# A change to a kernel

A Trainium2 kernel in Tile for eight cores. Each change is traced through the code before it is run; then its result is given, and at the end why.

## The reference

~~~python
import numpy as np
import jax
import jax.numpy as jnp
def _softmax(x, axis=-1):
    return jax.nn.softmax(x, axis=axis)
def _gelu(x):
    return jax.nn.gelu(x, approximate=True)
def _silu(x):
    return jax.nn.silu(x)
def _sigmoid(x):
    return jax.nn.sigmoid(x)
def _layernorm(x, axis=-1, eps=1e-05):
    m = jnp.mean(x, axis=axis, keepdims=True)
    v = jnp.var(x, axis=axis, keepdims=True)
    return (x - m) / jnp.sqrt(v + eps)
def _scatter_add(tgt, idx, src, axis=0):
    return tgt.at[idx].add(src)
def _segment_sum(src, seg, n):
    return jax.ops.segment_sum(src, seg, n)
kernel_name = 'mk_adj_preln_d1_adj_r2_0e4020'
def setup_float32(seed: int=0):
    np.random.seed(seed)
    _w = jnp.asarray
    def _rec_inputs():
        import jax
        import jax.numpy as jnp
        _gk = jax.random.key(0)
        x = -0.000929 + 1 * jax.random.normal(jax.random.fold_in(_gk, 1), (8192, 128), jnp.float32)
        _a = jax.random.bernoulli(jax.random.fold_in(_gk, 2), 0.000976562, (8192, 8192))
        _a = jnp.logical_or(_a, jnp.swapaxes(_a, -1, -2))
        _a = jnp.logical_or(_a, jnp.eye(8192, dtype=bool))
        _af = _a.astype(jnp.float32)
        adj = _af
        return (x, adj)
    x, adj = _rec_inputs()
    def _L0_gnn_setup():
        import jax, jax.numpy as jnp
        import numpy as np
        ALPHA = 0.2
        NEG_INF = -9000000000000000.0
        LN_EPS = 1e-05
        N = 2048
        IN_F = 128
        OUT_F = 128
        HEADS = 4
        HEAD_DIM = OUT_F // HEADS
        EDGE_PROB = 0.02
        key = jax.random.key(0)
        kx, ka, kw, kav = jax.random.split(key, 4)
        x = jax.random.normal(kx, (N, IN_F), dtype=jnp.float32)
        adj = jax.random.bernoulli(ka, EDGE_PROB, (N, N)).astype(jnp.float32)
        adj = jnp.maximum(adj, jnp.eye(N, dtype=jnp.float32))
        def xavier(k, shape, gain=1.414):
            fan_in, fan_out = (shape[0], shape[1])
            bound = gain * np.sqrt(6.0 / (fan_in + fan_out))
            return jax.random.uniform(k, shape, jnp.float32, -bound, bound)
        W = xavier(kw, (IN_F, OUT_F))
        a = xavier(kav, (2 * HEAD_DIM, 1))
        gamma = jnp.ones((OUT_F,), dtype=jnp.float32)
        beta = jnp.zeros((OUT_F,), dtype=jnp.float32)
        return {'x': x, 'adj': adj, 'W': W, 'a': a, 'gamma': gamma, 'beta': beta}
    _L0_gnn_all = _L0_gnn_setup()
    _L0_gnn_in = {k: v for k, v in _L0_gnn_all.items() if k in ('W', 'a', 'gamma', 'beta')}
    del _L0_gnn_all
    return {'x': x, 'adj': adj, 'L0_gnn_W': _L0_gnn_in['W'], 'L0_gnn_a': _L0_gnn_in['a'], 'L0_gnn_gamma': _L0_gnn_in['gamma'], 'L0_gnn_beta': _L0_gnn_in['beta']}
def reference_float32(x, adj, L0_gnn_W, L0_gnn_a, L0_gnn_gamma, L0_gnn_beta):
    import jax
    import jax.numpy as jnp
    def _L0_gnn_ref(x, adj, W, a, gamma, beta):
        import jax, jax.numpy as jnp
        import numpy as np
        ALPHA = 0.2
        NEG_INF = -9000000000000000.0
        LN_EPS = 1e-05
        N = 2048
        IN_F = 128
        OUT_F = 128
        HEADS = 4
        HEAD_DIM = OUT_F // HEADS
        EDGE_PROB = 0.02
        n = x.shape[0]
        head_dim = a.shape[0] // 2
        heads = W.shape[1] // head_dim
        h = (x @ W).reshape(n, heads, head_dim)
        src = jnp.einsum('nhd,d->nh', h, a[:head_dim, 0])
        dst = jnp.einsum('nhd,d->nh', h, a[head_dim:, 0])
        e = src[:, :, None] + dst.T[None, :, :]
        e = jnp.where(e > 0, e, ALPHA * e)
        mask = adj[:, None, :] > 0
        e = jnp.where(mask, e, NEG_INF)
        attn = jax.nn.softmax(e, axis=-1)
        out = jnp.einsum('nhm,mhd->nhd', attn, h)
        out = out.reshape(n, heads * head_dim)
        mu = jnp.mean(out, axis=-1, keepdims=True)
        var = jnp.var(out, axis=-1, keepdims=True)
        out = (out - mu) / jnp.sqrt(var + LN_EPS) * gamma + beta
        return out
    h = jnp.maximum(_layernorm(x, axis=-1), 0.0)
    x = x + _L0_gnn_ref(h, adj, L0_gnn_W, L0_gnn_a, L0_gnn_gamma, L0_gnn_beta)
    return x
_drawn_inputs = setup_float32
def setup_float32(seed=0):
    import zlib
    import numpy as np
    out = dict(_drawn_inputs(seed))
    spreads = {'L0_gnn_gamma': (1.0, 0.2), 'L0_gnn_beta': (0.0, 0.1)}
    factors = {}
    for name, (base, spread) in spreads.items():
        noise = np.random.default_rng([zlib.crc32(name.encode()), seed]).standard_normal(out[name].shape)
        drawn = base * np.exp(spread * noise) if base else spread * noise
        out[name] = jnp.asarray(drawn.astype(out[name].dtype))
    for name, factor in factors.items():
        out[name] = (out[name] * factor).astype(out[name].dtype)
    return out
def setup_inputs():
    return {k: jnp.asarray(v).astype(jnp.bfloat16) for k, v in setup_float32(0).items()}
def reference(**inputs):
    out = reference_float32(**{k: v.astype(jnp.float32) for k, v in inputs.items()})
    return jax.tree.map(lambda v: v.astype(jnp.bfloat16), out)
~~~

## The kernel

This version passes the check below.

~~~python
from concourse import mybir
import concourse.bass as bass
BF = mybir.dt.bfloat16
F32 = mybir.dt.float32
I32 = mybir.dt.int32
ACT = mybir.ActivationFunctionType
ALU = mybir.AluOpType
AX = mybir.AxisListType
P = 128
H = 4
D = 32
T = 8
R = 8
NB = R * T
FW = 33
GW = H * FW
GC = GW + H
EPS = 1e-5
NG = 4
NGRP = NB // NG
ORDER = [2 * r for r in range(R)] + [2 * r + 1 for r in range(R)]
B_IN_GROUP = {g: (0 if n == 0 else 1 if n % 3 == 2 else 2) for n, g in enumerate(ORDER)}
HEADS = [3, 2, 0, 1]
POS = [(s % 2) * 4 + s // 2 for s in range(T)]
def input_shard_spec():
    return {
        "adj": (("core_a", "core_b", "hbm"), None),
        "x": (("core_a", "core_b", "hbm"), None),
    }
def rsqrt(nc, pool, out, var, shape, tag):
    ve = pool.tile(shape, F32, name="ve" + tag)
    nc.vector.tensor_scalar(out=ve[:], in0=var, scalar1=EPS, scalar2=None, op0=ALU.add)
    ib = pool.tile(shape, I32, name="ib" + tag)
    nc.vector.tensor_scalar(
        out=ib[:], in0=ve[:].bitcast(I32), scalar1=1, scalar2=None, op0=ALU.logical_shift_right
    )
    nc.vector.tensor_scalar(
        out=out.bitcast(I32), in0=ib[:], scalar1=-1.0, scalar2=float(0x5F3759DF),
        op0=ALU.mult, op1=ALU.add,
    )
    nc.vector.tensor_scalar(out=ve[:], in0=ve[:], scalar1=-0.5, scalar2=None, op0=ALU.mult)
    t = pool.tile(shape, F32, name="nt" + tag)
    for _ in range(2):
        nc.vector.tensor_tensor(out=t[:], in0=out, in1=out, op=ALU.mult)
        nc.vector.tensor_tensor(out=t[:], in0=t[:], in1=ve[:], op=ALU.mult)
        nc.vector.scalar_tensor_tensor(
            out=out, in0=t[:], scalar=1.5, in1=out, op0=ALU.add, op1=ALU.mult
        )
def kernel(tc, ins, outs):
    nc = tc.nc
    adj, x = ins["adj"], ins["x"]
    W, a = ins["L0_gnn_W"], ins["L0_gnn_a"]
    gamma, beta = ins["L0_gnn_gamma"], ins["L0_gnn_beta"]
    out = outs[0]
    with (
        tc.sbuf_pool(name="const", bufs=1) as cp,
        tc.sbuf_pool(name="atp", bufs=6) as atp,
        tc.sbuf_pool(name="anp", bufs=3) as anp,
        tc.sbuf_pool(name="xp", bufs=2) as xpool,
        tc.sbuf_pool(name="pp", bufs=4) as ppool,
        tc.sbuf_pool(name="xgp", bufs=4) as xgpool,
        tc.sbuf_pool(name="pgp", bufs=4) as pgpool,
        tc.sbuf_pool(name="bp", bufs=4) as bpool,
    ):
        xj = cp.tile([P, T, P], BF, name="xj")
        nc.sync.dma_start(out=xj[:], in_=x[:, :].rearrange("(t p) f -> p t f", p=P))
        a_bc = cp.tile([P, 2, D], BF, name="a_bc")
        nc.scalar.dma_start(
            out=a_bc[:].rearrange("p s d -> p (s d)"),
            in_=a[:, :].rearrange("k o -> (o k)").partition_broadcast(P),
        )
        w_ext = cp.tile([P, 136], BF, name="w_ext")
        nc.sync.dma_start(out=w_ext[:, 0:128], in_=W[:, :])
        ebig = cp.tile([P, 3 * P], BF, name="ebig")
        nc.gpsimd.memset(ebig[:], 1.0)
        nc.gpsimd.affine_select(
            out=ebig[:], in_=ebig[:], compare_op=ALU.is_equal, fill=0.0,
            base=P, pattern=[[-1, 3 * P]], channel_multiplier=1,
        )
        ident = ebig[:, P : 2 * P]
        ones = cp.tile([P, P], BF, name="ones")
        nc.vector.memset(ones[:], 1.0)
        groups = {}
        def load_group(g):
            at = atp.tile([P, NG, T * P], BF, name="at")
            for u in range(2):
                nc.sync.dma_start_transpose(
                    out=at[:, :, u * 512 : (u + 1) * 512],
                    in_=adj[:, g * NG * P : (g + 1) * NG * P].rearrange("(m u) c -> u m c", u=2)[u],
                )
            groups.setdefault(g, [None, None])[0] = at
        def load_natural(g):
            nb = B_IN_GROUP[g]
            if nb == 0:
                groups[g][1] = False
                return
            an = anp.tile([P, T, nb * P], BF, name=f"an{nb}")
            c0 = (g + 1) * NG * P - nb * P
            for u in range(2):
                nc.sync.dma_start(
                    out=an[:].rearrange("p (b u) c -> u p b c", u=2)[u],
                    in_=adj[:, c0 : c0 + nb * P].rearrange("(b p u) c -> u p b c", p=P, u=2)[u],
                )
            groups[g][1] = an
        load_group(ORDER[0])
        xT = cp.tile([P, T * P], BF, name="xT")
        zT = cp.tile([P, T * P], BF, name="zT")
        stats = cp.tile([P, T, 6], F32, name="stats")
        mv = cp.tile([P, T, 2], F32, name="mv")
        rstd = cp.tile([P, T], F32, name="rstd")
        G_own = cp.tile([P, T, GC], BF, name="G_own")
        R_bc = cp.tile([P, H, T * P], BF, name="R_bc")
        rdiag = cp.tile([P, T, H, P], BF, name="rdiag")
        G = cp.tile([P, 2, R, T // 2, GC], BF, name="G")
        qall = cp.tile([P, 2, R, T // 2, H], F32, name="qall")
        neg1 = cp.tile([P, 1], F32, name="neg1")
        nc.vector.memset(neg1[:], -1.0)
        def warm(ps, n):
            for _ in range(n):
                nc.tensor.matmul(
                    ps[:].rearrange("p a b -> p (a b)")[:, 0:384], lhsT=ones[:], rhs=ebig[:],
                    start=True, stop=True, skip_group_check=True,
                )
        with tc.psum_pool(name="ps0", bufs=1) as ps0:
            px = ps0.tile([P, T * P], BF, name="px")
            pc = ps0.tile([P, T * P], F32, name="pc")
            pf = ps0.tile([P, T, 256], F32, name="pf")
            ph = ps0.tile([P, T, H], F32, name="ph")
            with tc.manual_schedule(engines={mybir.EngineType.DVE, mybir.EngineType.Activation, mybir.EngineType.PE}):
                center = cp.tile([P, P], BF, name="center")
                nc.vector.tensor_scalar(
                    out=center[:], in0=ident, scalar1=1.0, scalar2=-1.0 / P, op0=ALU.mult, op1=ALU.add
                )
                warm(pf, 6)
                for t in range(T):
                    nc.tensor.transpose(px[:, t * P : (t + 1) * P], xj[:, t, :], ident)
                for t in range(T):
                    nc.vector.bn_stats(out=stats[:, t, :], in_=xj[:, t, :])
                for t in range(T):
                    nc.vector.bn_aggr(out=mv[:, t, :], in_=stats[:, t, :])
                wa = cp.tile([P, 2, H, D], F32, name="wa")
                for s, half in ((0, 1), (1, 0)):
                    nc.vector.tensor_tensor(
                        out=wa[:, s],
                        in0=w_ext[:, 0:128].rearrange("p (h d) -> p h d", h=H),
                        in1=a_bc[:, half : half + 1, :].to_broadcast([P, H, D]),
                        op=ALU.mult,
                    )
                with nc.allow_low_precision("projection of W on a, used as a bf16 matmul operand"):
                    nc.vector.tensor_reduce(
                        out=w_ext[:, 128:136],
                        in_=wa[:].rearrange("p s h d -> p (s h) d"),
                        op=ALU.add,
                        axis=AX.X,
                    )
                for c in range(2):
                    cs = slice(c * 512, (c + 1) * 512)
                    nc.scalar.activation(out=xT[:, cs], in_=px[:, cs], func=ACT.Copy)
                    nc.tensor.matmul(pc[:, cs], lhsT=center[:], rhs=xT[:, cs], start=True, stop=True)
                for c in range(2):
                    cs = slice(c * 512, (c + 1) * 512)
                    nc.scalar.activation(out=zT[:, cs], in_=pc[:, cs], func=ACT.Relu)
                    for t in range(4 * c, 4 * c + 4):
                        nc.tensor.matmul(
                            pf[:, t, 0:136], lhsT=zT[:, t * P : (t + 1) * P], rhs=w_ext[:],
                            start=True, stop=True, skip_group_check=True,
                        )
                rsqrt(nc, cp, rstd[:], mv[:, :, 1], [P, T], "0")
                e = cp.tile([P, T, 8], F32, name="e")
                v = cp.tile([P, T, H], F32, name="v")
                vr = cp.tile([P, T, H], F32, name="vr")
                r_own = cp.tile([P, T, H], BF, name="r_own")
                nc.vector.tensor_tensor(
                    out=e[:], in0=pf[:, :, 128:136], in1=rstd[:].unsqueeze(2).to_broadcast([P, T, 8]), op=ALU.mult
                )
                nc.scalar.activation(out=v[:], in_=e[:, :, 0:4], func=ACT.Exp, scale=0.2)
                nc.scalar.activation(out=G_own[:, :, GW : GW + H], in_=e[:, :, 0:4], func=ACT.Exp, scale=0.8)
                nc.scalar.activation(out=r_own[:], in_=e[:, :, 4:8], func=ACT.Exp, scale=0.8)
                nc.vector.tensor_tensor(
                    out=vr[:], in0=v[:], in1=rstd[:].unsqueeze(2).to_broadcast([P, T, H]), op=ALU.mult
                )
                nc.vector.tensor_copy(
                    G_own[:, :, 0:GW].rearrange("p t (h k) -> p t h k", k=FW)[:, :, :, D : D + 1],
                    v[:].unsqueeze(3),
                )
                for c in range(2):
                    ts = slice(4 * c, 4 * c + 4)
                    nc.vector.tensor_tensor(
                        out=G_own[:, ts, 0:GW].rearrange("p t (h k) -> p t h k", k=FW)[:, :, :, 0:D],
                        in0=pf[:, ts, 0:128].rearrange("p t (h d) -> p t h d", d=D),
                        in1=vr[:, ts, :].unsqueeze(3).to_broadcast([P, 4, H, D]),
                        op=ALU.mult,
                    )
                rv = r_own[:].rearrange("p (b w) h -> p w b h", w=2)
                for u in range(2):
                    phv = ph[:].rearrange("p (b u) h -> p u b h", u=2)[:, u]
                    for w in range(2):
                        c0 = P * (1 - w) + u
                        nc.tensor.matmul(
                            phv, lhsT=ebig[:, c0 : c0 + 2 * P - 1 : 2], rhs=rv[:, w],
                            start=(u == 0 and w == 0), stop=(u == 1 and w == 1), skip_group_check=True,
                        )
                r_nat = cp.tile([P, T, H], BF, name="r_nat")
                nc.scalar.activation(out=r_nat[:], in_=ph[:], func=ACT.Copy)
                for h in HEADS:
                    eng = nc.gpsimd if h == HEADS[1] else nc.vector
                    eng.tensor_tensor(
                        out=rdiag[:, :, h, :],
                        in0=ident.unsqueeze(1).to_broadcast([P, T, P]),
                        in1=r_nat[:, :, h : h + 1].to_broadcast([P, T, P]),
                        op=ALU.mult,
                    )
        psA_cm = tc.psum_pool(name="psA", bufs=1)
        psA = psA_cm.__enter__()
        psY_cm = tc.psum_pool(name="psY", bufs=2)
        psY = psY_cm.__enter__()
        acc = psA.tile([P, T, 256], F32, name="acc")
        with tc.manual_schedule(engines={mybir.EngineType.Activation, mybir.EngineType.PE}):
            warm(acc, 3)
            for h in HEADS:
                pr = psY.tile([P, T * P], F32, name="y")
                for c in range(2):
                    nc.tensor.matmul(
                        pr[:, c * 512 : (c + 1) * 512], lhsT=ones[:],
                        rhs=rdiag[:].rearrange("p (b u) h c -> p u b h c", u=2)[:, c, :, h, :],
                        start=True, stop=True,
                    )
                nc.scalar.activation(out=R_bc[:, h, :], in_=pr[:], func=ACT.Copy)
                warm(acc, 1)
            warm(acc, 3)
        for g in ORDER[1:3]:
            groups[g] = [None, None]
            load_natural(g)
        with tc.collective(replica_groups=[list(range(R))], shared_outs=[G[:, 0], G[:, 1]], sems=2) as cc:
            for c in range(2):
                cc.remote_dma_broadcast_einops(
                    G[:, c].rearrange("p r t f -> p r (t f)"),
                    G_own[:, 4 * c : 4 * c + 4].rearrange("p t f -> p (t f)"),
                    remote_sem=cc.sems[c], repeat="R p f -> S p R f",
                )
            for c in range(2):
                cc.wait_inc(cc.sems[c], 16, acquire=[G[:, c]])
        nc.vector.tensor_copy(qall[:, 0], G[:, 0, :, :, GW:GC])
        def gcols(jb):
            r_, t_ = jb // T, jb % T
            return G[:, t_ // 4, r_, t_ % 4, :]
        def qcol(jb, n):
            r_, t_ = jb // T, jb % T
            return qall[:, t_ // 4, r_, t_ % 4, n : n + 1]
        a_jobs, b_jobs = [], []
        for g in ORDER:
            nb = B_IN_GROUP[g]
            for k in range(NG - nb):
                a_jobs.append((g, k))
            for k in range(nb):
                b_jobs.append((g, NG - nb + k, k))
        started = set()
        def first_of(s):
            bank = s // 2
            if bank in started:
                return False
            started.add(bank)
            return True
        def p_matmuls(p_ap, jb, h, pos, rhs):
            for s in range(T):
                nc.tensor.matmul(
                    acc[:, s, h * FW : (h + 1) * FW],
                    lhsT=p_ap[:, pos[s] * P : (pos[s] + 1) * P],
                    rhs=rhs[:, h * FW : (h + 1) * FW],
                    start=first_of(s), stop=False, skip_group_check=True,
                )
        def need(g, ahead, which):
            n = min(ORDER.index(g) + ahead, NGRP - 1)
            for x_ in ORDER[: n + 1]:
                if x_ not in groups:
                    groups[x_] = [None, None]
                if groups[x_][which] is None:
                    (load_group, load_natural)[which](x_)
        gb = cp.tile([P, 2, P], BF, name="gb")
        xi = cp.tile([P, T // 2, 2, P], BF, name="xi")
        def late_loads():
            nc.sync.dma_start(out=gb[:, 0, :], in_=gamma[:].partition_broadcast(P))
            nc.sync.dma_start(out=gb[:, 1, :], in_=beta[:].partition_broadcast(P))
            nc.sync.dma_start(out=xi[:], in_=x[:, :].rearrange("(b p u) f -> p b u f", p=P, u=2))
            nc.vector.tensor_copy(qall[:, 1], G[:, 1, :, :, GW:GC])
        events = []
        seq = 0
        def ev(t_, fn, *args):
            nonlocal seq
            events.append((t_, seq, fn, args))
            seq += 1
        live = {}
        def ts_max(dst, jb, h):
            nc.vector.tensor_scalar(
                out=dst, in0=R_bc[:, h, :], scalar1=qcol(jb, h), scalar2=1.0, op0=ALU.mult, op1=ALU.max,
            )
        def x_start(i, pn):
            g, k = a_jobs[i]
            need(g, 2, 0)
            for h in range(H - pn, H):
                xg = xgpool.tile([P, T * P], BF, name="xg")
                ts_max(xg[:], g * NG + k, h)
                live[("x", i, h)] = xg
        def a_start(i, pn):
            g, k = a_jobs[i]
            xm = xpool.tile([P, 3, T * P], BF, name="xm")
            for h in range(H - pn):
                ts_max(xm[:, h, :], g * NG + k, h)
            live[("xm", i)] = xm
        def a_mul(i, nd):
            g, k = a_jobs[i]
            xm = live.pop(("xm", i))
            pm = ppool.tile([P, 3, T * P], BF, name="pm")
            nc.vector.tensor_tensor(
                out=pm[:, 0:nd], in0=xm[:, 0:nd],
                in1=groups[g][0][:, k : k + 1, :].to_broadcast([P, nd, T * P]), op=ALU.mult,
            )
            live[("a", i)] = pm
        def g_start(i, h):
            g, k = a_jobs[i]
            pg = pgpool.tile([P, T * P], BF, name="pg")
            nc.gpsimd.tensor_tensor(out=pg[:], in0=live.pop(("x", i, h))[:], in1=groups[g][0][:, k, :], op=ALU.mult)
            live[("g", i, h)] = pg
        def a_end(i, h):
            g, k = a_jobs[i]
            jb = g * NG + k
            p_matmuls(live[("a", i)][:, h, :], jb, h, POS, gcols(jb))
        def g_end(i, h):
            g, k = a_jobs[i]
            p_matmuls(live.pop(("g", i, h))[:], g * NG + k, h, POS, gcols(g * NG + k))
        IDENT = list(range(T))
        def y_start(i, h, first):
            g, k, kb = b_jobs[i]
            jb = g * NG + k
            if first:
                need(g, 1, 1)
            an = groups[g][1]
            y = psY.tile([P, T * P], F32, name="y")
            for s in range(T):
                nc.tensor.matmul(
                    y[:, s * P : (s + 1) * P], lhsT=an[:, s, kb * P : (kb + 1) * P],
                    rhs=rdiag[:, s, h, :], start=s % 4 == 0, stop=s % 4 == 3, skip_group_check=True,
                )
            pb = bpool.tile([P, T * P], BF, name="pb")
            nc.scalar.activation(out=pb[:], in_=y[:], func=ACT.Relu, bias=neg1[:], scale=qcol(jb, h))
            live[("b", i, h)] = pb
        def b_end(i, h):
            g, k, kb = b_jobs[i]
            jb = g * NG + k
            p_matmuls(live.pop(("b", i, h))[:], jb, h, IDENT, gcols(jb))
        def a_term(i, n):
            g, k, kb = b_jobs[i]
            jb = g * NG + k
            need(g, 0, 0)
            for s in (2 * n, 2 * n + 1):
                nc.tensor.matmul(
                    acc[:, s, 0:GW], lhsT=groups[g][0][:, k, POS[s] * P : (POS[s] + 1) * P],
                    rhs=gcols(jb)[:, 0:GW],
                    start=first_of(s), stop=False, skip_group_check=True,
                )
        ev(20.0, late_loads)
        T_TS, T_PG = 0.397, 2.08
        T_TT = {2: 1.14, 3: 1.675}
        LAG = 1.6
        n_a, n_b = len(a_jobs), len(b_jobs)
        t_all = n_a * (H * T_TS + 2.5 * (T_TT[3] - T_TT[2]))
        pace = t_all / (n_b * H)
        tB = 0.6
        for i in range(n_b):
            for n, h in enumerate(HEADS):
                ev(tB - pace, y_start, i, h, n == 0)
                tB += pace
                ev(tB + 0.6, b_end, i, h)
                ev(tB + 0.6 + (9.0 if b_jobs[i][0] == ORDER[1] else 0.0), a_term, i, n)
        tD = tG = xready = 0.0
        pn = 2
        ev(-0.8, x_start, 0, pn)
        for i in range(n_a):
            nd = H - pn
            ev(tD, a_start, i, pn)
            tx = tD + T_TS * nd
            for n, h in enumerate(range(nd, H)):
                t0 = max(tG, xready + T_TS * (n + 1) + 0.1)
                tG = t0 + T_PG
                ev(t0, g_start, i, h)
                ev(tG + LAG, g_end, i, h)
            pn2 = 1 if tG > tD + 3.0 else 2
            if i + 1 < n_a:
                ev(tx, x_start, i + 1, pn2)
                xready = tx
                tx += T_TS * pn2
            ev(tx + 0.01, a_mul, i, nd)
            tD = tx + T_TT[nd]
            for h in range(nd):
                ev(tD + LAG + 0.45 * h, a_end, i, h)
            pn = pn2
        ET = mybir.EngineType
        with tc.manual_schedule(engines={ET.PE, ET.DVE, ET.Activation, ET.Pool, ET.SP}):
            for _, _, fn, args in sorted(events, key=lambda e: e[:2]):
                fn(*args)
            xb = cp.tile([P, T, P], F32, name="xb")
            nc.gpsimd.tensor_tensor(
                out=xb[:], in0=xi[:].rearrange("p b u f -> p (b u) f"),
                in1=gb[:, 1:2, :].to_broadcast([P, T, P]), op=ALU.add,
            )
        accv = acc[:, :, 0:GW].rearrange("p t (h k) -> p t h k", k=FW)
        res = cp.tile([P, T, P], BF, name="res")
        full = cp.tile([P, 2, R, 4 * P], BF, name="full")
        o = cp.tile([P, T, P], F32, name="o")
        with tc.manual_schedule(engines={ET.DVE}):
            for c in range(2):
                ts = slice(4 * c, 4 * c + 4)
                rec = cp.tile([P, 4, H], F32, name=f"rec{c}")
                nc.vector.reciprocal(rec[:].unsqueeze(3), accv[:, ts, :, D : D + 1])
                nc.vector.tensor_tensor(
                    out=o[:, ts, :].rearrange("p t (h d) -> p t h d", d=D), in0=accv[:, ts, :, 0:D],
                    in1=rec[:].unsqueeze(3).to_broadcast([P, 4, H, D]), op=ALU.mult,
                )
                st2 = cp.tile([P, 4, 6], F32, name=f"st2{c}")
                mv2 = cp.tile([P, 4, 2], F32, name=f"mv2{c}")
                for t in range(4):
                    nc.vector.bn_stats(out=st2[:, t, :], in_=o[:, 4 * c + t, :])
                for t in range(4):
                    nc.vector.bn_aggr(out=mv2[:, t, :], in_=st2[:, t, :])
                rstd2 = cp.tile([P, 4], F32, name=f"rstd2{c}")
                rsqrt(nc, cp, rstd2[:], mv2[:, :, 1], [P, 4], f"e{c}")
                for t in range(4):
                    s = 4 * c + t
                    nc.vector.scalar_tensor_tensor(
                        out=o[:, s, :], in0=o[:, s, :], scalar=mv2[:, t, 0:1], in1=gb[:, 0, :],
                        op0=ALU.subtract, op1=ALU.mult,
                    )
                for t in range(4):
                    s = 4 * c + t
                    nc.vector.scalar_tensor_tensor(
                        out=res[:, s, :], in0=o[:, s, :], scalar=rstd2[:, t : t + 1], in1=xb[:, s, :],
                        op0=ALU.mult, op1=ALU.add,
                    )
        psY_cm.__exit__(None, None, None)
        psA_cm.__exit__(None, None, None)
        with tc.collective(replica_groups=[list(range(R))], shared_outs=[full[:, 0], full[:, 1]], sems=2) as cc:
            for c in range(2):
                cc.remote_dma_broadcast_einops(
                    full[:, c], res[:, 4 * c : 4 * c + 4].rearrange("p t f -> p (t f)"),
                    remote_sem=cc.sems[c], repeat="R p f -> S p R f",
                )
            for c in range(2):
                cc.wait_inc(cc.sems[c], 16, acquire=[full[:, c]])
        for c in range(2):
            ov = out[:, :].rearrange("(r c b p u) f -> c p r b (u f)", r=R, c=2, b=2, p=P)[c]
            for b in range(2):
                eng = nc.sync if b == 0 else nc.scalar
                eng.dma_start(
                    out=ov[:, :, b, :],
                    in_=full[:, c].rearrange("p r (b w) -> p r b w", b=2)[:, :, b, :],
                )
~~~

## The check

Each version is built for the chip and then run in the instruction-level simulator with its race detector on. The run must end, and the outputs must be finite and agree with the reference within bounds. A version can fail by a data race, a semaphore race, a deadlock, NaN or inf, wrong values, a read of memory that it has not written, or a refusal by the build. The simulator fills memory that was never written with NaN and refuses most reads of bytes that still belong to an earlier tile. Tile gives a tile its slot at its first write; tiles of one tag take their slots in the order in which the code first writes them, while other ready work may be reordered; a deadlock over slots is found when the kernel is built.

## Change 1, to the kernel above

~~~diff
--- before.py
+++ after.py
@@ -14,7 +14,10 @@
 NB = R * T
 FW = 33
 GW = H * FW
-GC = GW + H
+GC = GW + 3 * H
+NORM2 = 11.0
+CLAMP = 38.0
+BIG = 1e30
 EPS = 1e-5
 NG = 4
 NGRP = NB // NG
@@ -80,6 +83,11 @@
         ident = ebig[:, P : 2 * P]
         ones = cp.tile([P, P], BF, name="ones")
         nc.vector.memset(ones[:], 1.0)
+        full = cp.tile([P, 2, R, 4 * P], BF, name="full")
+        ident32 = cp.tile([P, P], F32, name="ident32")
+        ones32 = cp.tile([P, P], F32, name="ones32")
+        Dm = cp.tile([P, T], F32, name="Dm")
+        nd = cp.tile([P, 2, R, T // 2, H], F32, name="nd")
         groups = {}
         def load_group(g):
             at = atp.tile([P, NG, T * P], BF, name="at")
@@ -153,10 +161,19 @@
                         op=ALU.add,
                         axis=AX.X,
                     )
+                sq = cp.tile([P, 8], BF, name="sq")
+                nc.vector.tensor_tensor(out=sq[:], in0=w_ext[:, 128:136], in1=w_ext[:, 128:136], op=ALU.mult)
                 for c in range(2):
                     cs = slice(c * 512, (c + 1) * 512)
                     nc.scalar.activation(out=xT[:, cs], in_=px[:, cs], func=ACT.Copy)
                     nc.tensor.matmul(pc[:, cs], lhsT=center[:], rhs=xT[:, cs], start=True, stop=True)
+                nc.tensor.matmul(
+                    pf[0:1, 0, 248:256], lhsT=ones[:, 0:1], rhs=sq[:], start=True, stop=True, skip_group_check=True,
+                )
+                n2 = cp.tile([1, 1], F32, name="n2")
+                nc.vector.tensor_reduce(out=n2[:], in_=pf[0:1, 0, 248:256], op=ALU.max, axis=AX.X)
+                unsafe = cp.tile([1, 1], I32, name="unsafe")
+                nc.vector.tensor_scalar(out=unsafe[:], in0=n2[:], scalar1=NORM2, scalar2=None, op0=ALU.is_gt)
                 for c in range(2):
                     cs = slice(c * 512, (c + 1) * 512)
                     nc.scalar.activation(out=zT[:, cs], in_=pc[:, cs], func=ACT.Relu)
@@ -173,9 +190,14 @@
                 nc.vector.tensor_tensor(
                     out=e[:], in0=pf[:, :, 128:136], in1=rstd[:].unsqueeze(2).to_broadcast([P, T, 8]), op=ALU.mult
                 )
-                nc.scalar.activation(out=v[:], in_=e[:, :, 0:4], func=ACT.Exp, scale=0.2)
-                nc.scalar.activation(out=G_own[:, :, GW : GW + H], in_=e[:, :, 0:4], func=ACT.Exp, scale=0.8)
-                nc.scalar.activation(out=r_own[:], in_=e[:, :, 4:8], func=ACT.Exp, scale=0.8)
+                ec = cp.tile([P, T, 8], F32, name="ec")
+                nc.vector.tensor_scalar(
+                    out=ec[:], in0=e[:], scalar1=CLAMP, scalar2=-CLAMP, op0=ALU.min, op1=ALU.max
+                )
+                nc.gpsimd.tensor_copy(G_own[:, :, GW + H : GC].bitcast(F32), e[:, :, 0:4])
+                nc.scalar.activation(out=v[:], in_=ec[:, :, 0:4], func=ACT.Exp, scale=0.2)
+                nc.scalar.activation(out=G_own[:, :, GW : GW + H], in_=ec[:, :, 0:4], func=ACT.Exp, scale=0.8)
+                nc.scalar.activation(out=r_own[:], in_=ec[:, :, 4:8], func=ACT.Exp, scale=0.8)
                 nc.vector.tensor_tensor(
                     out=vr[:], in0=v[:], in1=rstd[:].unsqueeze(2).to_broadcast([P, T, H]), op=ALU.mult
                 )
@@ -227,7 +249,12 @@
                     )
                 nc.scalar.activation(out=R_bc[:, h, :], in_=pr[:], func=ACT.Copy)
                 warm(acc, 1)
-            warm(acc, 3)
+            warm(acc, 1)
+            for b in range(4):
+                nc.tensor.matmul(
+                    acc[:, 2 * b : 2 * b + 2, :].rearrange("p a b -> p (a b)"), lhsT=ebig[:, 0:P], rhs=xT[:, 0:512],
+                    start=True, stop=False, skip_group_check=True,
+                )
         for g in ORDER[1:3]:
             groups[g] = [None, None]
             load_natural(g)
@@ -240,7 +267,7 @@
                 )
             for c in range(2):
                 cc.wait_inc(cc.sems[c], 16, acquire=[G[:, c]])
-        nc.vector.tensor_copy(qall[:, 0], G[:, 0, :, :, GW:GC])
+        nc.vector.tensor_copy(qall[:, 0], G[:, 0, :, :, GW : GW + H])
         def gcols(jb):
             r_, t_ = jb // T, jb % T
             return G[:, t_ // 4, r_, t_ % 4, :]
@@ -254,21 +281,94 @@
                 a_jobs.append((g, k))
             for k in range(nb):
                 b_jobs.append((g, NG - nb + k, k))
-        started = set()
-        def first_of(s):
-            bank = s // 2
-            if bank in started:
-                return False
-            started.add(bank)
-            return True
         def p_matmuls(p_ap, jb, h, pos, rhs):
             for s in range(T):
                 nc.tensor.matmul(
                     acc[:, s, h * FW : (h + 1) * FW],
                     lhsT=p_ap[:, pos[s] * P : (pos[s] + 1) * P],
                     rhs=rhs[:, h * FW : (h + 1) * FW],
-                    start=first_of(s), stop=False, skip_group_check=True,
-                )
+                    start=False, stop=False, skip_group_check=True,
+                )
+        def slow_path():
+            M = full[:].rearrange("p c r w -> p (c r w)").bitcast(F32).rearrange("p (h n) -> p h n", h=H)
+            nc.vector.tensor_copy(ident32[:], ident)
+            nc.vector.memset(ones32[:], 1.0)
+            G32 = G[:, :, :, :, GW + H : GC].bitcast(F32)
+            nc.vector.tensor_scalar(out=nd[:], in0=G32, scalar1=CLAMP, scalar2=-CLAMP, op0=ALU.min, op1=ALU.max)
+            nc.vector.tensor_scalar(out=nd[:], in0=nd[:], scalar1=-0.2, scalar2=None, op0=ALU.mult)
+            def col(tile, jb, h):
+                r_, t_ = jb // T, jb % T
+                return tile[:, t_ // 4, r_, t_ % 4, h : h + 1]
+            def over_partitions(cols):
+                y = psY.tile([P, T * P], F32, name="y")
+                for c in range(2):
+                    dg = pgpool.tile([P, T * P], BF, name="pg")
+                    dgv = dg[:].bitcast(F32).rearrange("p (t c) -> p t c", t=4)
+                    nc.vector.tensor_tensor(
+                        out=dgv, in0=ident32[:].unsqueeze(1).to_broadcast([P, 4, P]),
+                        in1=cols[:, 4 * c : 4 * c + 4].unsqueeze(2).to_broadcast([P, 4, P]), op=ALU.mult,
+                    )
+                    nc.tensor.matmul(
+                        y[:, c * 512 : (c + 1) * 512], lhsT=ones32[:], rhs=dgv, start=True, stop=True,
+                    )
+                return y
+            Uv, t32 = [
+                xpool.tile([P, 3, T * P], BF, name="xm")[:, 0:2, :].rearrange("p a n -> p (a n)").bitcast(F32)
+                for _ in range(2)
+            ]
+            def masks():
+                for jb in range(NB):
+                    A = xgpool.tile([P, T * P], BF, name="xg")
+                    for u in range(2):
+                        nc.sync.dma_start_transpose(
+                            out=A[:, u * 512 : (u + 1) * 512],
+                            in_=adj[:, jb * P : (jb + 1) * P].rearrange("(m u) c -> u m c", u=2)[u],
+                        )
+                    nc.vector.tensor_scalar(out=Uv, in0=A[:], scalar1=BIG, scalar2=-BIG, op0=ALU.mult, op1=ALU.add)
+                    yield jb
+            S = []
+            for h in range(H):
+                y = over_partitions(e[:, :, 4 + h])
+                sh = ppool.tile([P, 3, T * P], BF, name="pm")
+                S.append(sh[:, 0:2, :].rearrange("p a n -> p (a n)").bitcast(F32))
+                nc.vector.tensor_copy(
+                    S[h].rearrange("p (u m) -> p u m", u=2), y[:].rearrange("p (m u) -> p u m", u=2)
+                )
+            nc.vector.memset(M, -BIG)
+            for jb in masks():
+                for h in range(H):
+                    nc.vector.scalar_tensor_tensor(
+                        out=M[:, h], in0=Uv, scalar=col(G32, jb, h), in1=M[:, h], op0=ALU.add, op1=ALU.max
+                    )
+            for h in range(H):
+                y = psY.tile([P, T * P], F32, name="y")
+                for t in range(T):
+                    nc.tensor.transpose(y[:, t * P : (t + 1) * P], M[:, h, t * P : (t + 1) * P], ident32[:])
+                nc.vector.tensor_reduce(
+                    out=Dm[:], in_=y[:].rearrange("p (t c) -> p t c", t=T), op=ALU.max, axis=AX.X
+                )
+                y = over_partitions(Dm[:])
+                nc.vector.tensor_tensor(out=M[:, h], in0=S[h], in1=y[:], op=ALU.add)
+                nc.vector.scalar_tensor_tensor(
+                    out=M[:, h], in0=M[:, h], scalar=0.2, in1=M[:, h], op0=ALU.mult, op1=ALU.max
+                )
+            for jb in masks():
+                for h in range(H):
+                    nc.vector.tensor_scalar(
+                        out=t32, in0=S[h], scalar1=col(G32, jb, h), scalar2=None, op0=ALU.add
+                    )
+                    nc.vector.scalar_tensor_tensor(
+                        out=t32, in0=t32, scalar=0.2, in1=t32, op0=ALU.mult, op1=ALU.max
+                    )
+                    nc.vector.tensor_tensor(out=t32, in0=t32, in1=M[:, h], op=ALU.subtract)
+                    nc.vector.tensor_tensor(out=t32, in0=t32, in1=Uv, op=ALU.add)
+                    pb = bpool.tile([P, T * P], BF, name="pb")
+                    nc.scalar.activation(out=pb[:], in_=t32, func=ACT.Exp, bias=col(nd, jb, h))
+                    p_matmuls(pb[:], jb, h, POS, gcols(jb))
+            nc.vector.memset(G[:], 0.0)
+        flag = nc.values_load(unsafe[0:1, 0:1], min_val=0, max_val=1)
+        with tc.If(flag > 0, preferred_fallthrough_block=False):
+            slow_path()
         def need(g, ahead, which):
             n = min(ORDER.index(g) + ahead, NGRP - 1)
             for x_ in ORDER[: n + 1]:
@@ -282,7 +382,7 @@
             nc.sync.dma_start(out=gb[:, 0, :], in_=gamma[:].partition_broadcast(P))
             nc.sync.dma_start(out=gb[:, 1, :], in_=beta[:].partition_broadcast(P))
             nc.sync.dma_start(out=xi[:], in_=x[:, :].rearrange("(b p u) f -> p b u f", p=P, u=2))
-            nc.vector.tensor_copy(qall[:, 1], G[:, 1, :, :, GW:GC])
+            nc.vector.tensor_copy(qall[:, 1], G[:, 1, :, :, GW : GW + H])
         events = []
         seq = 0
         def ev(t_, fn, *args):
@@ -356,7 +456,7 @@
                 nc.tensor.matmul(
                     acc[:, s, 0:GW], lhsT=groups[g][0][:, k, POS[s] * P : (POS[s] + 1) * P],
                     rhs=gcols(jb)[:, 0:GW],
-                    start=first_of(s), stop=False, skip_group_check=True,
+                    start=False, stop=False, skip_group_check=True,
                 )
         ev(20.0, late_loads)
         T_TS, T_PG = 0.397, 2.08
@@ -405,7 +505,6 @@
             )
         accv = acc[:, :, 0:GW].rearrange("p t (h k) -> p t h k", k=FW)
         res = cp.tile([P, T, P], BF, name="res")
-        full = cp.tile([P, 2, R, 4 * P], BF, name="full")
         o = cp.tile([P, T, P], F32, name="o")
         with tc.manual_schedule(engines={ET.DVE}):
             for c in range(2):
~~~

### Trace

1. Hunks, in order.
   - Constants: GC goes from 136 to 144; NORM2, CLAMP and BIG appear.
   - Const pool: `full` is created earlier; `ident32`, `ones32`, `Dm` and `nd` are new.
   - Prologue: `sq`, one matmul into `pf[0:1, 0, 248:256]`, `n2`, `unsafe`.
   - `ec` clamps `e`; GpSimd copies raw `e` into `G_own[:, :, 136:144]` viewed as F32.
   - Two `warm` calls are dropped; four zeroing matmuls cover the four banks of `acc`.
   - `qall` copies now stop at `GW + H`.
   - `first_of` is removed; every `acc` matmul in `p_matmuls` and `a_term` has `start=False`.
   - `slow_path` is added under `tc.If(flag > 0)`, using tags `xm`, `pm`, `xg`, `pg`, `pb`, `y`, and `G`, `acc`, `full`.

2. SBUF space, with every tile rounded up to 32 bytes per partition. In `cp`:
   - `xj` 2048, `a_bc` 128, `w_ext` 288, `ebig` 768, `ones` 256, `full` 16384: 19872.
   - `ident32` and `ones32` 1024, `Dm` 32, `nd` 1024: 21952.
   - `xT`, `zT` 4096, `stats`, `mv`, `rstd` 288: 26336.
   - `G_own` 2304, `R_bc` and `rdiag` 16384, `G` 18432, `qall` 1024, `neg1` 32: 64512.
   - `center` 256, `wa` 1024, `sq`/`n2`/`unsafe` 96, first rsqrt 96, `e` through `r_nat` 896: 66880.
   - `gb`, `xi` 2560, `xb` 4096, `res` 2048, `o` 4096, epilogue tiles 640: 80320.

   The other pools are atp 49152, anp 6144+12288, xp 12288, pp 24576, and three times 8192, which is 129024. The total is 209344. The Trainium skill's SBUF page gives about 208 KiB usable, 212992 bytes. It fits with about 3,500 to spare.

3. The widened G. Is column 136 aligned for F32? The row is 288 bytes and the offset 272, both multiples of 4; eight BF columns become four F32. The broadcast moves `4*144 = 576` elements per rank on both sides. Writers of `G_own`: columns 0:132 by DVE, 132:136 by ACT, 136:144 by GpSimd. The GpSimd source is `e` in SBUF, not `pf`, so the engine may read it. Every byte of the row is written before the broadcast, and the tracked writes of `G_own` order it.

4. Could those raw F32 bytes do harm as BF? The low half of an F32 has an all-ones bf16 exponent about once in 256, so some of the 4096 values per core look like NaN or inf in the BF view. Compute readers of G are `gcols`, sliced to at most column 132, and `qall`, now `GW : GW + H`. Neither touches 136:144; keeping `GW:GC` would also have broken the shape. Only the DMA carries the bytes under the BF name, and it copies without arithmetic. Whether a finiteness check looks at that copy is not in the printed lines; it remains a risk.

5. The norm matmul. `lhsT=ones[:, 0:1]`, `rhs=sq[:]` gives [1, 8], column sums of squares, in `pf` bank 0. It starts a group with `start=True`; no accumulation is open there, because every `pf` group is a single matmul. Does the DVE reduce collide with the following `pf[:, 0, 0:136]` write in that bank? Tile serialises same-bank pairs of different engines. PE order is warm, transposes, `pc`, norm, then `pf`; DVE order is `w_ext`, `sq`, `n2`, `unsafe`, rsqrt. The PE's wait on `n2` needs only DVE work that waits on the earlier norm matmul, and ACT's `zT` waits on neither. No cycle. Later writes and reads of `pf` use columns 0:136, so 248:256 is not disturbed.

6. The flag value. W is uniform within 0.2165, variance 0.0156; `a` within about 0.43, so 32 squares sum to about 1.97. Each projected entry has variance about 0.031 and 128 of them sum to about 4. The largest of eight should be well under 11, so `unsafe` is 0 and all cores take the fast path. `is_gt` writes 0 or 1 into an I32 tile, and `values_load` reads that tile, so the read depends on the DVE write.

7. The clamp. |e| has a spread of about 2, far from 38, so `ec` equals `e`, and `v`, `G_own` and `r_own` keep their values.

8. Zeroing of `acc`. `ebig` is one where `c = p + 128`, so `ebig[:, 0:P]` is all zero. `xT[:, 0:512]` is finite. The output for b=0 is `acc[:, 0:2, :]`, 512 F32, exactly bank 0; b=3 covers 6:8, bank 3. `start=True` overwrites with zero and sets the bits of all columns. Does an earlier `warm(acc, 1)` survive? It is on PE in the same manual order, ahead, so it is overwritten.

9. `start=False` everywhere in `p_matmuls` and `a_term`. With first_mm the skill's PSUM page says bits over the bank are cleared and the named elements written; without it a set bit means accumulate. First trip: the first `p_matmuls` or `a_term` write lands on zero with the bit set, giving the product. A middle trip and the last simply add. The sums match the old ones whatever job comes first. `acc` needs no order between jobs.

10. `slow_path` operands, since the build traces them. `over_partitions` multiplies F32 `ones32` with a 512-column F32 `dgv`, one bank per matmul. F32 transposes write F32 `y`, the input dtype. `Uv` and `t32` are 2048 BF viewed as 1024 F32. `M` is 8192 BF viewed as 4×1024 F32. The mask transpose takes [512, 128] BF from DRAM into [128, 512] in SBUF on the sync queue, legal for HWDGE. Each DVE op has at most one PSUM tensor input: `M[:, h] = S[h] + y` has `S` in SBUF. The 5-D `G32` access merges its c, r, t dims to step 72.

11. Slots. `xm` has 2 bufs for `Uv`, `t32`; `pm` 4 for the four `S`; `y` 2, and a new `y` comes only after the previous one's reader is issued; `pg`, `xg`, `pb` rotate over 4. None of the held tiles outlives `slow_path`, so the later `xm` and `pm` users get slots. No build deadlock follows. The loop's `nd = H - pn` rebinds the name only after `slow_path` was called.

12. Early `full`. Could peers write it while M is live? The second collective receives into `full` in program order after the If, so its tracked accesses follow those of M. On the fast path M is not touched, and the final DMAs read `full` only after `cc.wait_inc(..., acquire=[full[:, c]])`. G is likewise read only after its own acquire.

13. Removed lines. Dropping two `warm` calls and `first_of` removes no wait. `late_loads` still copies `qall[:, 1]` after G arrives.

14. Weighing. No step gives a certain fault. The riskiest new access is the BF-typed broadcast of raw F32 columns; `G[:, 0, :, :, GW : GW + H]` and the 33-column slices keep compute away from it. The builder's handling of the If is the second uncertainty. The forecast is a pass.

Verdict before the run: it passes the check (chance of passing: 71 in 100).

### Result

The version produced NaN or inf.

~~~text
concourse.bass_interp.WorkerFailure: Worker process crashed during simulation: 4 (exit code 1)
Worker 4 raised bass_rust.NonfiniteError: G_own_142 has 5 nan elements, 0.006781684027777778%
~~~

## Trying a fix

Step 4 named this risk. On worker 4, `G_own_142` has 5 NaN: 0.00678% means 73728 elements, one broadcast of 128 × 576 BF values. The repair must carry `e` in finite BF values: a rounded part plus a remainder, summed in `slow_path`.

~~~diff
--- before.py
+++ after.py
@@ -89,4 +89,5 @@
         Dm = cp.tile([P, T], F32, name="Dm")
         nd = cp.tile([P, 2, R, T // 2, H], F32, name="nd")
+        e32 = cp.tile([P, 2, R, T // 2, H], F32, name="e32")
         groups = {}
         def load_group(g):
@@ -195,5 +196,9 @@
                     out=ec[:], in0=e[:], scalar1=CLAMP, scalar2=-CLAMP, op0=ALU.min, op1=ALU.max
                 )
-                nc.gpsimd.tensor_copy(G_own[:, :, GW + H : GC].bitcast(F32), e[:, :, 0:4])
+                nc.vector.tensor_copy(G_own[:, :, GW + H : GW + 2 * H], e[:, :, 0:4])
+                nc.vector.tensor_tensor(
+                    out=G_own[:, :, GW + 2 * H : GC], in0=e[:, :, 0:4],
+                    in1=G_own[:, :, GW + H : GW + 2 * H], op=ALU.subtract,
+                )
                 nc.scalar.activation(out=v[:], in_=ec[:, :, 0:4], func=ACT.Exp, scale=0.2)
                 nc.scalar.activation(out=G_own[:, :, GW : GW + H], in_=ec[:, :, 0:4], func=ACT.Exp, scale=0.8)
@@ -294,5 +299,10 @@
             nc.vector.tensor_copy(ident32[:], ident)
             nc.vector.memset(ones32[:], 1.0)
-            G32 = G[:, :, :, :, GW + H : GC].bitcast(F32)
+            Gf = G[:].rearrange("p c r t f -> p (c r t) f")
+            nc.vector.tensor_tensor(
+                out=e32[:].rearrange("p c r t h -> p (c r t) h"),
+                in0=Gf[:, :, GW + H : GW + 2 * H], in1=Gf[:, :, GW + 2 * H : GC], op=ALU.add,
+            )
+            G32 = e32[:]
             nc.vector.tensor_scalar(out=nd[:], in0=G32, scalar1=CLAMP, scalar2=-CLAMP, op0=ALU.min, op1=ALU.max)
             nc.vector.tensor_scalar(out=nd[:], in0=nd[:], scalar1=-0.2, scalar2=None, op0=ALU.mult)
~~~

Every broadcast column is now a finite BF number, so the source no longer holds NaN patterns. Two BF parts keep about 16 significant bits of `e`, enough for the slow path. `e32` adds 1024 bytes, leaving about 2,500 of the trace's about 3,500. The two DVE operations add no new engine to the chain. The remaining risk is a second fault that the NaN hid, in the flag, the conditional arm or the early `full`, none of which the failed run is shown to have passed. Chance of passing: 77 in 100.

The patched version passed the check.

The pass bears out that F32 bits under the BF name were the fault. The patch cures it: other bits are now stored and sent. The word "must" in the try is too strong: sending the four values from a tile of their own in F32 would also keep such bits out of a BF operand, though no run shows it. It gives up the exact F32 of `e` and moves the copy from GpSimd to DVE. By step 6's estimate the arm is not taken, so the `e32` sum was likely built but not executed. No other printed line sends such bits. The patched version was not run on a chip.

## Why change 1 failed

The check counts NaN in an access's elements under its own dtype, so an F32 mantissa half that happens to form a bf16 NaN fails in a BF operand even where nothing computes on it. The rule comes from the message, which names no instruction; the broadcast is likely the reader. Before the change every column of `G_own` was written as true bf16.

On a chip only the checker objects: the Trainium skill's DMA page makes plain copy the default operation, both sides are BF so nothing is cast, and compute reads these columns only through the F32 view.

The trace in hindsight. Step 4 found the place and the rate, and named the DMA as the carrier, but went no further than "it remains a risk". Its list "Compute readers of G are `gcols` ... and `qall`" is also incomplete: `slow_path` reads columns 136:144 through `G32`, without harm because that view is F32.

With the step's own 4096 values per core, about 16 bad cells per core were due, about 128 over eight cores. The fault was thus nearly certain if the DMA's operand was checked, and step 14's "No step gives a certain fault" underrated it.

Steps 1 and 13 say that two `warm` calls are dropped. No call is: the last one goes from `warm(acc, 3)` to `warm(acc, 1)`, which drops two matmuls. Step 2's sum recounts correctly.

To carry over. When F32 bits are packed into a bf16 tile through `bitcast`, check every later access under the bf16 name, a broadcast's source included, and, where the low halves are arbitrary, multiply the 1-in-256 rate by the number of packed F32 values.
